# A change to a kernel

A Trainium2 kernel in raw Bass. Each change is traced through the code before it is run; then its result is given, and at the end why.

## The inputs

From the reference program:

~~~python
kernel_name = 'mk_conv_attn_hybrid_d4_conv_nchw256_r4_0a10c4'
~~~

The reference program's inputs, by name, type and shape:

~~~text
x: float32 [8, 64, 16, 16]
L0_conv_w_off: float32 [27, 64, 3, 3]
L0_conv_b_off: float32 [27]
L0_conv_w_dcn: float32 [64, 64, 3, 3]
L0_conv_b_dcn: float32 [64]
L1_conv_phi_w: float32 [24, 256]
L1_conv_phi_b: float32 [24]
L1_conv_rms_w: float32 [256]
L1_conv_alpha_pre: float32 [1]
L1_conv_alpha_post: float32 [1]
L1_conv_alpha_res: float32 [1]
L1_conv_conv_w: float32 [64, 64, 3, 3]
L1_conv_conv_b: float32 [64]
L2_attn_w_qkv: float32 [64, 1536]
L2_attn_w_proj: float32 [512, 64]
L2_attn_b_proj: float32 [64]
L2_ffn_Wg: float32 [64, 8]
L2_ffn_bg: float32 [8]
L2_ffn_W1: float32 [8, 64, 256]
L2_ffn_b1: float32 [8, 256]
L2_ffn_W2: float32 [8, 256, 64]
L2_ffn_b2: float32 [8, 64]
L3_attn_Wp: float32 [32, 64]
L3_attn_bp: float32 [32]
L3_attn_Wg: float32 [1, 32]
L3_ffn_gate_w: float32 [64, 16]
L3_ffn_gate_b: float32 [16]
L3_ffn_w1: float32 [16, 64, 128]
L3_ffn_w2: float32 [16, 64, 128]
L3_ffn_w3: float32 [16, 128, 64]
~~~

## The kernel

This version passes the check below. Parts that the changes do not touch are left out, as marked.

~~~python
from contextlib import ExitStack
import numpy as np
import concourse.bass as bass
from concourse import mybir
ALU = mybir.AluOpType
ACT = mybir.ActivationFunctionType
AX = mybir.AxisListType
F32 = mybir.dt.float32
F32R = mybir.dt.float32r
B, C, HH, WW = 8, 64, 16, 16
S = HH * WW
P = 128
# ... lines 13 to 16 left out
TAPS = 9
NOFF = 3 * TAPS
# ... lines 19 to 37 left out
CONST, NCONST = layout(("ident", P), ("pair_mean", P), ("half_mean", P), ("base", PT * 2 * TAPS), ("grid", WW),
                       ("causal", 2 * P), ("band", P), ("band_prev", P), ("sel_half", P), ("sel_image", J),
                       ("desc", E3), ("neg_half", 4), ("euler", 4), ("part_sum", 2 * NOFF), ("halves", C))
W64, NW64 = layout(("w_dcn", TAPS * C), ("conv_b", 1), ("b_dcn", 1), ("phi", STREAMS * NPHI), ("rms", STREAMS),
                   ("wg2", E2), ("wp", A3), ("wg3", E3))
WCV, NWCV = layout(("w_off", TAPS * NOFF), ("w_conv", TAPS * C))
# ... lines 44 to 51 left out
def shape_constants():
# ... lines 53 to 57 left out
    base = np.zeros((P, PT, TAPS, 2), np.float32)
    for pt in range(PT):
        s = pt * P + p
        for k in range(TAPS):
# ... lines 62 to 66 left out
    c[:, CONST["band"]] = (p[:, None] <= p[None]) & (p[:, None] > p[None] - WINDOW)
    c[:, CONST["band_prev"]] = p[:, None] - P > p[None] - WINDOW
    c[:B, CONST["sel_half"]] = np.arange(B)[:, None] // J == p[None] // C
    c[:B, CONST["sel_image"]] = np.arange(B)[:, None] % J == np.arange(J)[None]
    c[:, CONST["desc"]] = E3 - np.arange(E3)
    c[:, CONST["neg_half"]] = -0.5
    c[:, CONST["euler"]] = np.e
    c[:, CONST["part_sum"]] = (p[:, None] % (2 * NOFF) == np.arange(2 * NOFF)) & (p[:, None] < 4 * NOFF)
    c[:, CONST["halves"]] = p[:, None] % C == np.arange(C)[None]
    return c
IMAGES, STEPS = B, B * HEADS
def projections(a):
    return [("q", a, i) for i in range(HPAIRS)] + [("v", a, i) for i in range(PT)]
def on_side(name):
    return name[2] % 2 == 1
DIAG_AT, XT_AT, YA_AT = 21, (22, 29), (7, 27, 38)
DVE_HALVES = 0
GATES_AT = 4
POOL_HALVES = tuple(min(40, 2 * s) for s in range(21))
MID_INVERSE, END_INVERSE = range(2, 22), range(1, 21)
def assisted(n):
    return True
POWER_1 = 3
SPLIT_AT = (25, 33, 41)
def projections_at(a):
    return {0: (2, 3, 4, 5, 6, 7), 3: (4, 5, 5, 6, 6, 7)}.get(a, (0, 1, 2, 3, 4, 5))
def attention_fills(s):
    a, i = divmod(s, HEADS)
    out = []
    if s == GATES_AT:
        out.append(("gS", 0))
    if s == DIAG_AT:
        out.append(("cB", 0))
    if s < 2:
        out.append(("q", 0, 2 + s))
    i -= 2 * (a == 0)
    n = projections_at(a).index(i + 2 * (a == 0)) if i + 2 * (a == 0) in projections_at(a) else None
    if a + 1 < IMAGES and n is not None:
        out += projections(a + 1)[n:n + projections_at(a).count(i + 2 * (a == 0))]
    if s in YA_AT:
        out.append(("yA", YA_AT.index(s) + 1))
    if s in XT_AT:
        out.append(("xT", XT_AT.index(s) + 2))
    if i == 6 and a >= 3 and a % 2 == 1:
        out.append(("yB", (a - 3) // 2))
    if i == 7 and a >= 3 and a % 2 == 1:
        out.append(("gB", (a - 3) // 2))
    if i == 1 and a in (4, 6):
        out.append(("zB", (a - 4) // 2))
    return out
FIRST_FILLS = {0: (("zB", 2),), 1: (("tB", 0),), 2: (("tB", 1),), 4: (("tB", 2),), 5: (("yB", 3),), 6: (("gB", 3),), 7: (("zB", 3),),
               10: (("fC", 0),), 13: (("yC", 0),), 15: (("tB", 3),), 16: (("pC", 0),), 18: (("wC", 0),), 19: (("fC", 1),),
               21: (("yD", 0),), 22: (("gD", 0),), 23: (("yC", 1),), 24: (("pC", 1),), 25: (("zD", 0),), 26: (("fC", 2),),
               28: (("wC", 1),), 29: (("tD", 0),), 31: (("yD", 1),)}
SECOND_FILLS = {0: (("gD", 1),), 2: (("yC", 2), ("pC", 2),), 3: (("zD", 1), ("fC", 3),), 5: (("wC", 2),), 6: (("tD", 1),),
                8: (("yD", 2), ("gD", 2),), 9: (("zD", 2),), 11: (("yC", 3),), 12: (("pC", 3),), 13: (("fE", 0), ("tD", 2),),
                15: (("oT", 0), ("wC", 3),), 19: (("yD", 3),), 21: (("gD", 3),), 22: (("zD", 3), ("fE", 1), ("oT", 1),), 23: (("tD", 3),),
                26: (("fE", 2),), 29: (("oT", 2),)}
PAIRS2, PAIRS3 = E2 // 2, E3 // 2
UNITS2, UNITS3 = 4 * PAIRS2, 4 * PAIRS3
HID_BANKS = (0, 1, 2, 6)
OUT_BANKS = (3, 4)
SILU_BANKS = (0, 2)
V_BANKS = (1, 6, 5)
WIDE = 4
STORE_AT = 7
FIRST_PROJECTIONS = [("q", 0, 0), ("q", 0, 1), ("v", 0, 0), ("v", 0, 1)]
FILLS = [("xT", 0), ("yA", 0)] + FIRST_PROJECTIONS + [("xT", 1)]
for _s in range(STEPS):
    FILLS += attention_fills(_s)
for _fills in (FIRST_FILLS, SECOND_FILLS):
    for _n in sorted(_fills):
        FILLS += _fills[_n]
FILLS += [("fE", 3), ("oT", 3)]
TRIPLE = 3
ST_TAPS = 6
X1_AT = (5, 8)
HAT_AT = {2: (1, 0), 5: (1, 1), 9: (2, 0), 11: (2, 1), 15: (3, 0), 17: (3, 1)}
VARIANCE_AT, SQUARE_AT, MEAN_AT, POOLED_AT, LOGITS_AT = (9, 1), (9, 3), (10, 1), (10, 3), (11, 1)
HALVES = (6, 34, 38)
# ... lines 147 to 152 stand in the diff
SIDE = {name: n for n, name in enumerate(f for f in FILLS if f[0] in ("q", "v") and on_side(f))}
FILL = {name: n for n, name in enumerate(f for f in FILLS if f not in SIDE)}
FILLS = list(FILL)
def hybrid_kernel(nc, x, w64, wcv, wat, w128, wexp, rows, consts, out):
    with ExitStack() as ctx:
        def sem(name):
            return ctx.enter_context(nc.semaphore(name))
        def tensor(stack, name, *shape, dtype=F32):
            return stack.enter_context(nc.sbuf_tensor(name, [P, *shape], dtype))
        PS = ctx.enter_context(nc.psum_tensor("PS", [P, 8, 512], F32))
        def sb(name, *shape, dtype=F32):
            return tensor(ctx, name, *shape, dtype=dtype)
        cst = sb("cst", NCONST)
        wc = sb("wc", NW64)
        wk = sb("wk", NW128)
        rw = sb("rw", NROWS)
        score_arena = sb("score_arena", 9 * 384 + 648)
        w_off = score_arena[:, 2304:2790].rearrange("p (k n) -> p k n", k=TAPS)
        w_conv = score_arena[:, 1152:2304].rearrange("p (k n) -> p k n", k=TAPS)
        G2 = [score_arena[:, at:at + 648].rearrange("p (j y x) -> p j y x", j=2, y=PADW) for at in (0, 3456)]
        X = sb("X", J, S)
        X1 = sb("X1", J, S)
        stat = sb("stat", J, 6)
        mv = sb("mv", 2, J, 2)
        gmv = sb("gmv", J, 2)
        small = sb("small", 64)
        T = sb("T", NT, C)
        Y = sb("Y", NT, C)
        Y2 = sb("Y2", NT, 3 * C)
        lnst = sb("lnst", 3, NT)
        AVH = sb("AVH", 3 * 512, dtype=F32R)
        AVL = sb("AVL", 3 * 512, dtype=F32R)
        minus = AVL[:, 0:P]
        sw = sb("sw", 2 * (E2 + A3 + E3), dtype=F32R)
        coord = sb("coord", NT, 2 * TAPS)
        mask = sb("mask", NT, TAPS)
        weff = sb("weff", NPHI)
        phr = sb("phr", STREAMS, NPHI)
        PB = sb("PB", B)
        cf = sb("cf", 2, NPHI)
        ef = sb("ef", 2, NPHI)
        al = sb("al", NPHI)
        neg_one = sb("neg_one", 1)
        mh = sb("mh", 2, STREAMS, 2)
        mn = sb("mn", 2, STREAMS)
        V = sb("V", 2, 3)
        V3 = sb("V3", 2, J, 3)
        gs = sb("gs", 2, 2, 3)
        CB = sb("CB", J, 3)
        bb = sb("bb", J)
        MS, PR, PTs = (score_arena[:, o * 1152:(o + 1) * 1152].rearrange("p (u n) -> p u n", u=3) for o in range(3))
        nmx = sb("nmx", 3, 2)
        rsum = sb("rsum", 2, PT, HEADS)
        rinv = sb("rinv", 2, PT, HEADS)
        tg = sb("tg", 8, CHUNK * E3)
        gate = sb("gate", 2, NT, E3)
        PJ = sb("PJ", CHUNK, A3)
        WX = sb("WX", CHUNK, C + 1)
        wy = sb("wy", CHUNK, C)
        with ExitStack() as early:
            hats_t = tensor(early, "hats", NT, 2 * TAPS, WW)
            U = tensor(early, "U", NT, TAPS * C)
            wa = tensor(early, "wa", NWAT)
            with ExitStack() as split:
                GH = tensor(split, "GH", J, S, dtype=F32R)
                GL = tensor(split, "GL", J, S, dtype=F32R)
                DH = tensor(split, "DH", TAPS * C, dtype=F32R)
                DL = tensor(split, "DL", TAPS * C, dtype=F32R)
            st_mem = tensor(early, "st_mem", ST_TAPS * 2 * 2 * S)
            ST = st_mem[:].rearrange("p (u h t s) -> p u h t s", u=ST_TAPS, h=2, t=PT)
            with ExitStack() as first:
                G = tensor(first, "G", J, S)
                GHP = tensor(first, "GHP", J, PADW, PADW, dtype=F32R)
                GLP = tensor(first, "GLP", J, PADW, PADW, dtype=F32R)
                WO = tensor(first, "WO", TAPS, 4 * NOFF, dtype=F32R)
                OT = tensor(first, "OT", J, S)
            prods = [tensor(early, f"prod{n}", PT * 2, TRIPLE, S)[:] for n in range(3)]
        prods.append(Y2[:].rearrange("p t c -> p (t c)").rearrange("p (b k q) -> p b k q", b=2 * PT, k=TRIPLE))
        hats = hats_t[:]
        QH = sb("QH", 2, HEADS, S, dtype=F32R)
# ... lines 233 to 324 left out
        g2_ready = sem("g2_ready")
# ... lines 326 to 349 left out
        conv_ready = sem("conv_ready")
# ... lines 351 to 370 left out
        probs_ready = sem("probs_ready")
# ... lines 372 to 397 left out
        TAP_STEPS = J * TAPS
# ... lines 399 to 401 left out
        def _(sp):
# ... lines 403 to 406 left out
            for h in range(2):
                sp.dma_start(w_off[h * C:(h + 1) * C, :, h * NOFF:(h + 1) * NOFF],
                             wcv[:, WCV["w_off"]].rearrange("c (t o) -> c t o", t=TAPS)).then_inc(off_block_loaded, 16)
# ... lines 410 to 413 left out
            for h in range(2):
                sp.dma_start(w_conv[h * C:(h + 1) * C, :, h * C:(h + 1) * C],
                             wcv[:, WCV["w_conv"]].rearrange("c (t o) -> c t o", t=TAPS)).then_inc(conv_block_loaded, 16)
# ... lines 417 to 700 left out
        def _(act):
# ... lines 702 to 749 left out
                    nc.scalar.activation(mask[:], mask[:], ACT.Sigmoid).then_inc(mask_ready, 1)
                if n in (2, 4):
                    hat(0, n // 2 - 1)
            def batch_apply(b):
                act.wait_ge(x1_norm_ready, b + 1)
                for j in (2 * b, 2 * b + 1):
                    nc.scalar.activation(G2[b][:, j % 2, 1:HH + 1, 1:WW + 1], img(X1)[:, j], ACT.Identity, bias=small[:, 12 + j:13 + j],
                                         scale=small[:, 4 + j:5 + j]).then_inc(g2_ready, 1)
            def batch_exp(b):
                act.wait_ge(logits_scaled, b + 1)
                nc.scalar.activation(ef[0:B, b], ef[0:B, b], ACT.Exp).then_inc(exp_ready, 1)
            def batch_bias(b):
                if b == 0:
                    act.wait_ge(cb_ready, 1)
                    cbp = PS[:, 7, 32:36].rearrange("p (j k) -> p j k", k=2)
                else:
                    act.wait_ge(misc_filled, FILL["gS", 0] + 1)
                    cbp = PS[:, 7, 0:4].rearrange("p (j k) -> p j k", k=2)
                js = BATCHES[b]
                nc.scalar.activation(CB[:, js, 1:3], cbp, ACT.Copy).then_inc(cb_copied, 1)
                ins = nc.scalar.activation(bb[:, js], cbp[:, :, 1], ACT.Copy, scale=w_("conv_b"))
                if b == 0:
                    ins.then_inc(cb_copied, 1)
                    act.wait_ge(cb_copied, 2)
                else:
                    ins.then_inc(misc_free, 1)
                    act.wait_ge(cb_copied, 3)
                    act.wait_ge(misc_free, FILL["gS", 0] + 1)
                for j in (2 * b, 2 * b + 1):
                    nc.scalar.activation(X1[:, j], X1[:, j], ACT.Identity, bias=bb[:, j:j + 1]).then_inc(x1_biased, 1)
            act.wait_ge(pads_zeroed, 4)
            for i in range(TAP_STEPS):
                if i >= ST_TAPS:
                    act.wait_ge(tap_done, i - ST_TAPS + 1)
                for h in range(2):
                    m = 2 * i + h
                    act.wait_ge(st_ready, m + 1)
                    nc.scalar.activation(ST[:, i % ST_TAPS, h].rearrange("p t s -> p (t s)"), PS[:, T_BANKS[m % 6], :],
                                         ACT.Copy).then_inc(st_copied, 1)
                if i in HAT_AT:
                    hat(*HAT_AT[i])
                if i == ACT_LOAD:
                    nc.scalar.activation(small[:, 44:44 + J], c_("euler"), ACT.Exp).then_inc(exp_loaded, 1)
                if i == ACT_NORM:
                    batch_apply(0)
                if i == ACT_EXP:
                    batch_exp(0)
            batch_bias(0)
            def copy_av(to, ready):
                nc.scalar.activation(to[:, 0:1024].rearrange("p (a n) -> p a n", a=2), PS[:, 1:3, :], ACT.Copy).then_inc(ready, 1)
                nc.scalar.activation(to[:, 1024:1536].rearrange("p (a n) -> p a n", a=2), PS[:, 3:5, 0:256], ACT.Copy).then_inc(ready, 1)
            act.wait_ge(av_ready, 1)
            copy_av(AVH, avh_ready)
            batch_apply(1)
            nc.scalar.activation(small[:, 40:40 + J], c_("euler"), ACT.Sqrt).then_inc(table_loaded, 1)
            act.wait_ge(lnvar_ready, 1)
            nc.scalar.activation(lnst[:, 1, 0:4], lnst[:, 1, 0:4], ACT.Sqrt).then_inc(ln_sd_ready, 1)
            act.wait_ge(av_taken, 1)
            copy_av(AVL, avl_ready)
            act.wait_ge(table_loaded, 2)
            nc.scalar.activation(small[:, 44:44 + J], c_("euler"), ACT.Exp).then_inc(table_loaded, 1)
            def project(name):
                kind, a, i = name
                if on_side(name):
                    act.wait_ge(side_filled, SIDE[name] + 1)
                else:
                    act.wait_ge(misc_filled, FILL[name] + 1)
                bank = PS[:, 2 if on_side(name) else 7, :]
                if kind == "q":
                    nc.scalar.activation(QH[:, a % 2, 2 * i:2 * i + 2, :].rearrange("p g n -> p (g n)"), bank, ACT.Copy).then_inc(qh_copied, 1)
                else:
                    nc.scalar.activation(VV[:, a % 2, i, :], bank, ACT.Copy).then_inc(side_free if on_side(name) else misc_free, 1)
            def copy_probs(v):
                act.wait_ge(pT_ready, v + 1)
                if v >= 3:
                    act.wait_ge(pv_done, v - 2)
                nc.scalar.activation(PTs[:, v % 3, :], PS[:, 3 + v % 2, 0:384], ACT.Copy).then_inc(pT_copied, 1)
            for name in FIRST_PROJECTIONS:
                project(name)
            for s in range(STEPS + 1):
                if s < STEPS:
                    a, g = divmod(s, HEADS)
                    act.wait_ge(masked_ready, s + 1)
                    if s >= 3:
                        act.wait_ge(pT_ready, s - 2)
                    if g == 0 and a >= 2:
                        act.wait_ge(heads_normed, 2 * (a - 1))
                    for qt in range(PT):
                        cols = slice(0, P) if qt == 0 else slice(P, 3 * P)
                        ins = nc.scalar.activation(PR[:, s % 3, cols], MS[:, s % 3, cols], ACT.Exp, bias=nmx[:, s % 3, qt:qt + 1],
                                                   scale=-1.0, accum_out=rsum[:, a % 2, qt, g:g + 1])
                    ins.then_inc(probs_ready, 1)
                if s >= 1:
                    copy_probs(s - 1)
                if s < STEPS:
                    if s == GATES_AT:
                        batch_bias(1)
                    for name in attention_fills(s):
                        if name[0] in ("q", "v"):
                            project(name)
                if s == 0:
                    batch_exp(1)
            act.wait_ge(w128_loaded, 16)
            def tanh(c):
                act.wait_ge(misc_free, FILL["pC", c] + 1)
                nc.scalar.activation(PJ[:], PJ[:], ACT.Tanh).then_inc(tanh_done, 1)
            scaled = [0]
            def y_high(c, twice):
                scaled[0] += 1
                act.wait_ge(yn_ready, scaled[0])
                ts = slice(4 * c, 4 * c + 4)
                if twice:
                    nc.scalar.activation(Y2[:, ts].rearrange("p t (r c) -> p t r c", r=3)[:, :, 0:3:2, :].bitcast(F32R),
                                         Y[:, ts].unsqueeze(2).to_broadcast([P, CHUNK, 2, C]), ACT.Copy).then_inc(y2hi_ready, 1)
                else:
                    nc.scalar.activation(Y2[:, ts, 0:C].bitcast(F32R), Y[:, ts], ACT.Copy).then_inc(y2hi_ready, 1)
            def y_evac(name, c):
                act.wait_ge(misc_filled, FILL[name, c] + 1)
                nc.scalar.activation((YX if name[0] == "z" else YTs)[:, c * CW:(c + 1) * CW], PS[:, 7, :], ACT.Copy).then_inc(misc_free, 1)
            def output(c):
                act.wait_ge(misc_filled, FILL["oT", c] + 1)
                nc.scalar.activation(X[:, c, :], PS[:, 7, 0:2 * P], ACT.Copy).then_inc(misc_free, 1)
            turns = [0]
            def copy_rows(name, c):
                turns[0] += 1
                if turns[0] >= 3:
                    act.wait_ge(gate_stored, 16 * (turns[0] - 2))
                E = E2 if name == "tB" else E3
                act.wait_ge(misc_filled, FILL[name, c] + 1)
                nc.scalar.activation(gate_rows[0:E, c % 2], PS[0:E, 7, :], ACT.Copy).then_inc(misc_free, 1)
            for n in range(4 * UNITS2):
                u, i = divmod(n, 4)
                r = tile2(u, i)
                act.wait_ge(hid2_ready, n // 2 + 1)
                if n >= 4:
                    act.wait_ge(out2_done, (n - 4) // 2 + 1)
                nc.scalar.activation(hid[:, n % 4], PS[:, HID_BANKS[n % 4], :], ACT.Gelu,
                                     bias=wk[:, W128["b1"]][:, r:r + 1]).then_inc(gelu_done, 1)
                if n == 1:
                    y_evac("zB", 2)
                if n == 4:
                    copy_rows("tB", 0)
                if n == 9:
                    copy_rows("tB", 1)
                    y_high(3, True)
                    copy_rows("tB", 2)
                if n == 11:
                    y_evac("yB", 3)
                if n == 17:
                    y_evac("zB", 3)
                if n == 25:
                    y_high(0, False)
                if n == 27:
                    y_evac("yC", 0)
                if n == 31:
                    copy_rows("tB", 3)
                if n == 33:
                    tanh(0)
                if n == 42:
                    y_high(0, True)
                if n == 43:
                    y_evac("yD", 0)
                if n == 45:
                    y_high(1, False)
                if n == 47:
                    y_evac("yC", 1)
# ... lines 916 to 967 left out
        def _(dve):
# ... lines 969 to 1027 left out
            step(nc.vector.tensor_tensor(c_("base").rearrange("p (a k) -> p a k", a=PT), c_("base").rearrange("p (a k) -> p a k", a=PT),
                                         rw[:, ROWS["b_off"]][:, 0:2 * TAPS].unsqueeze(1).to_broadcast([P, PT, 2 * TAPS]), ALU.add))
# ... lines 1030 to 1035 left out
            for t in range(PT):
                for h in range(2):
                    nc.vector.tensor_tensor(mo[:, t, h], om[:, t, h, :, 2 * TAPS:NOFF],
                                            rw[:, ROWS["b_off"]][:, 2 * TAPS:NOFF].unsqueeze(1).to_broadcast([P, J, TAPS]),
                                            ALU.add).then_inc(mask_logits_ready, 1)
            for t in range(PT):
                for h in range(2):
                    step(nc.vector.tensor_tensor(co[:, t, h], om[:, t, h, :, 0:2 * TAPS],
                                                 c_("base").rearrange("p (a k) -> p a k", a=PT)[:, t].unsqueeze(1).to_broadcast([P, J, 2 * TAPS]), ALU.add))
# ... lines 1045 to 1051 left out
            def hat_diff(j):
                nc.vector.tensor_tensor(chunk(j), coord[:, 4 * j:4 * j + 4].rearrange("p t k -> p (t k)").unsqueeze(2).to_broadcast([P, 8 * TAPS, WW]),
                                        c_("grid").unsqueeze(1).to_broadcast([P, 8 * TAPS, WW]), ALU.subtract).then_inc(hat_diff_ready, 1)
# ... lines 1055 to 1057 left out
            def x1_add(j):
                dve.wait_ge(tap_done, TAPS * (j + 1))
# ... lines 1060 to 1133 left out
            for j in range(J):
# ... lines 1135 to 1137 left out
                step(nc.vector.tensor_tensor(hx, hx, mask[:, 4 * j:4 * j + 4].rearrange("p t k -> p (t k)").unsqueeze(2).to_broadcast([P, 4 * TAPS, WW]),
# ... lines 1139 to 1142 left out
                for t in range(TAPS // TRIPLE):
# ... lines 1144 to 1183 left out
            def add_conv(j):
                dve.wait_ge(conv_ready, j // 2 + 1)
# ... lines 1186 to 1578 left out
        def _(pe):
# ... lines 1580 to 1588 left out
            for r in range(2):
                for part, ready, image in ((0, ghp_ready, GHP), (1, glp_ready, GLP)):
                    pe.wait_ge(ready, 2 * r + 2)
                    for k in range(TAPS):
                        ky, kx = divmod(k, 3)
                        ins = mm(PS[0:4 * NOFF, 5 + r, :], WO[:, k, :], image[:, 2 * r:2 * r + 2, ky:ky + HH, kx:kx + WW],
                                 start=(part + k == 0), stop=(part == 1 and k == TAPS - 1))
# ... lines 1596 to 1621 left out
            def interpolate(v):
                j, k = divmod(v, TAPS)
# ... lines 1624 to 1628 left out
                for qt in range(PT):
                    for h in range(2):
                        ins = mm(PS[h * C:(h + 1) * C, 5 + j % 2, 0:S], U[:, 4 * j + 2 * qt + h, k * C:(k + 1) * C],
                                 ST[:, v % ST_TAPS, h, qt], start=(k + qt == 0), stop=(k + qt == TAPS))
# ... lines 1633 to 1649 left out
            def conv(r, lo, hi):
                pe.wait_ge(g2_ready, 2 * r + 2)
                for k in range(lo, hi):
                    ky, kx = divmod(k, 3)
                    ins = mm(PS[:, 5 + r, :], w_conv[:, k, :], G2[r][:, :, ky:ky + HH, kx:kx + WW], start=(k == 0), stop=(k == TAPS - 1))
                if hi == TAPS:
                    ins.then_inc(conv_ready, 1)
            for i in range(TAP_STEPS):
                j, k = divmod(i, TAPS)
# ... lines 1659 to 1678 left out
                if i in CONV_AT:
# ... lines 1680 to 1683 left out
                    conv(0, n * TAPS // len(CONV_AT), (n + 1) * TAPS // len(CONV_AT))
# ... lines 1685 to 1742 left out
                    for g in (2 * i, 2 * i + 1):
                        for r, w in enumerate((AVH, AVL)):
                            ins = mm(PS[:, bank, (g % 2) * S:(g % 2 + 1) * S], w[:, g * P:(g + 1) * P], YTs[:, a * S:(a + 1) * S],
                                     start=(r == 0), stop=(r == 1))
                else:
                    for r, w in enumerate((AVH, AVL)):
                        ins = mm(PS[:, bank, :], YTs[:, (2 * a + i) * P:(2 * a + i + 1) * P], w[:, 2 * 512:3 * 512], start=(r == 0), stop=(r == 1))
                ins.then_inc(side_filled if on_side(name) else misc_filled, 1)
            def small_projection(name, c, weight, width):
                take(name, c)
                at, n = SW[weight][0], 2 * width
                for q in range(CHUNK):
                    t = 4 * c + q
                    ins = mm(PS[:, 7, q * n:(q + 1) * n], YTs[:, t * P:(t + 1) * P], sw[:, 2 * at:2 * at + n], start=True, stop=True)
                ins.then_inc(misc_filled, 1)
            def window(c):
                pe.wait_ge(wx_ready, c + 1)
                take("wC", c)
                n = 2 * (C + 1)
                wxv = WX[:].rearrange("p (h t) c -> p t h c", t=PT)
                mm(PS[:, 7, 0:n], c_("band"), wxv[:, 0], start=True, stop=True)
                mm(PS[:, 7, n:2 * n], c_("band"), wxv[:, 1], start=True, stop=False)
                mm(PS[:, 7, n:2 * n], c_("band_prev"), wxv[:, 0], start=False, stop=True).then_inc(misc_filled, 1)
            def token_sum(name, c):
                late = name == "fE" and c == 3
                if late:
                    pe.wait_ge(acc_added, added(UNITS2 + UNITS3 - 1))
                else:
                    pe.wait_ge(acc_added, added(PAIRS2 * (c + 1) if name == "fC" else UNITS2 + PAIRS3 * (c + 1)))
                take(name, c)
                for q in range(CHUNK):
                    ins = mm(PS[:, 7, q * C:(q + 1) * C], acc[:, c % 2, q * P:(q + 1) * P], c_("halves"), start=True, stop=not late)
                    if late:
                        if q == 0:
                            pe.wait_ge(combined, UNITS2 + UNITS3)
                        ins = mm(PS[:, 7, q * C:(q + 1) * C], weighted[:, (UNITS2 + UNITS3 - 1) % 2, q * P:(q + 1) * P], c_("halves"), start=False, stop=True)
                ins.then_inc(misc_filled, 1)
            def result(c):
                pe.wait_ge(misc_free, FILL["fE", c] + 1)
                take("oT", c)
                for h in range(2):
                    t = 4 * c + 2 * h
                    ins = nc.tensor.transpose(PS[:, 7, h * P:(h + 1) * P], T[:, t:t + 2, :].rearrange("p t c -> p (t c)"), ident)
                ins.then_inc(misc_filled, 1)
            def wait_projection(name):
                if on_side(name):
                    pe.wait_ge(side_free, SIDE[name] + 1)
                else:
                    pe.wait_ge(misc_free, FILL[name] + 1)
            def scores(s):
                a, g = divmod(s, HEADS)
                if g % 2 == 0:
                    wait_projection(("q", a, g // 2))
                if s >= 2:
                    pe.wait_ge(masked_ready, s - 1)
                for qt in range(PT):
                    cols = slice(0, P) if qt == 0 else slice(P, 3 * P)
                    for r, w in enumerate((QH, QL)):
                        ins = mm(PS[:, s % 2, cols], w[:, a % 2, g, qt * P:(qt + 1) * P], YTs[:, a * S:a * S + (qt + 1) * P],
                                 start=(r == 0), stop=(r == 1))
                ins.then_inc(scores_ready, 1)
            pe.wait_ge(avh_ready, 2)
            query_weights(True)
            transpose_x(0)
            value_weights(True)
            pe.wait_ge(minus_ready, 1)
            for n, (bank, width) in enumerate(((1, 512), (2, 512), (3, 256), (4, 256))):
                at = 512 * n if n < 2 else 1024 + 256 * (n - 2)
                ins = mm(PS[:, bank, 0:width], minus, AVH[:, at:at + width], start=False, stop=True)
            ins.then_inc(av_taken, 1)
            square_means(1)
            conv(1, 0, CONV_SPLIT[0])
            transpose_y("yA", 0)
            conv(1, CONV_SPLIT[0], CONV_SPLIT[1])
            pe.wait_ge(avl_ready, 2)
            pe.wait_ge(misc_free, FILL["yA", 0] + 1)
            project(FIRST_PROJECTIONS[0])
            project(FIRST_PROJECTIONS[1])
            conv(1, CONV_SPLIT[1], CONV_SPLIT[2])
            scores(0)
            project(FIRST_PROJECTIONS[2])
# ... lines 1824 to 1830 stand in the diff
                    pe.wait_ge(probs_ready, v + 1)
                    if v >= 2:
                        pe.wait_ge(pT_copied, v - 1)
                    for k in range(3):
                        ins = nc.tensor.transpose(PS[:, 3 + v % 2, k * P:(k + 1) * P], PR[:, v % 3, k * P:(k + 1) * P], ident)
# ... lines 1836 to 1841 stand in the diff
                    if v == 4:
                        pe.wait_ge(conv_added, J)
                    if g % 4 == 0 and a >= 1:
                        pe.wait_ge(heads_normed, 2 * a - 1 + g // 4)
                    if g == 0:
                        wait_projection(("v", a, 0))
                        wait_projection(("v", a, 1))
                    pe.wait_ge(pT_copied, v + 1)
                    vh = slice(g * C, (g + 1) * C)
                    o = PS[:, 5 + g // 4, (g % 4) * P:(g % 4 + 1) * P]
                    mm(o[:, 0:C], PTs[:, v % 3, 0:P], VV[:, a % 2, 0, vh], start=True, stop=True)
                    mm(o[:, C:P], PTs[:, v % 3, P:2 * P], VV[:, a % 2, 0, vh], start=True, stop=False)
                    mm(o[:, C:P], PTs[:, v % 3, 2 * P:3 * P], VV[:, a % 2, 1, vh], start=False, stop=True).then_inc(pv_done, 1)
                if s < STEPS:
                    for what in attention_fills(s):
                        if what[0] in ("q", "v"):
                            project(what)
                        elif what[0] in ("yA", "yB", "zB"):
                            transpose_y(*what)
                        elif what[0] == "xT":
                            transpose_x(what[1])
                        elif what[0] == "gS":
                            pe.wait_ge(v3_ready, 2)
                            take(*what)
                            mm(PS[:, 7, 0:4].rearrange("p (j k) -> p j k", k=2), spread, V3[0:B, 1, BATCHES[1], 1:3], start=True,
                               stop=True).then_inc(misc_filled, 1)
                        elif what[0] == "cB":
                            pe.wait_ge(v3_diag_ready, 2)
                            take(*what)
                            mm(PS[:, 7, 0:2], spread, V3[0:B, 1, BATCHES[1], 0], start=True, stop=True).then_inc(misc_filled, 1)
                        else:
                            pe.wait_ge(swl_ready, 3)
                            small_projection(*what, "wg2", E2)
            def more(what):
                kind, c = what
                if kind in ("yB", "yC", "yD", "zB", "zD"):
                    transpose_y(kind, c)
                elif kind == "gB":
                    small_projection(kind, c, "wg2", E2)
                elif kind == "pC":
                    small_projection(kind, c, "wp", A3)
                elif kind == "gD":
                    small_projection(kind, c, "wg3", E3)
                elif kind == "wC":
                    window(c)
                elif kind in ("tB", "tD"):
                    gate_turn(kind, c)
                elif kind in ("fC", "fE"):
                    token_sum(kind, c)
                else:
                    result(c)
            def gate_turn(name, c):
                m, E = (0, E2) if name == "tB" else (1, E3)
                pe.wait_ge(gate_ready, 4 * m + c + 1)
                take(name, c)
                for q in range(CHUNK):
                    ins = mm(PS[0:E, 7, q * P:(q + 1) * P], gate[:, m, 4 * c + q, 0:E], ident, start=True, stop=True)
                ins.then_inc(misc_filled, 1)
            def split_pair(banks, m, tiles, c):
                cs = slice(c * CW, (c + 1) * CW)
                for k, (w, ys) in enumerate(((WH, (YTs, YX)), (WL, (YTs, YX)), (WH, (YX, YTs)))):
                    for i in range(2):
                        hs = slice(i * C, (i + 1) * C)
                        ins = mm(PS[:, banks[i], :], w[hs, m, tiles[i] * P:(tiles[i] + 1) * P], ys[i][hs, cs], start=(k == 0), stop=(k == 2))
                return ins
            def first_out(q):
                u, ht = divmod(q, 2)
                if ht == 0 and u >= 2:
                    pe.wait_ge(combined, u - 1)
                pe.wait_ge(gelu_done, 2 * q + 2)
                for i in range(2):
                    r = tile2(u, 2 * ht + i)
                    ins = mm(PS[i * C:(i + 1) * C, OUT_BANKS[u % 2], :], wk[:, W128["w2_2"]][:, r * C:(r + 1) * C],
                             hid[:, (2 * q + i) % 4], start=(ht == 0), stop=(ht == 1))
                ins.then_inc(out2_done, 1)
            def second_out(r):
                u = UNITS2 + r
                pe.wait_ge(combined, u - 1)
                pe.wait_ge(prod3_done, 2 * r + 2)
                for i in range(2):
# ... lines 1922 to 2008 left out
~~~

## The check

Each version is built for the chip and then run in the instruction-level simulator with its race detector on. The run must end, and the outputs must be finite and agree with the reference within bounds. A version can fail by a data race, a semaphore race, a deadlock, NaN or inf, wrong values, a read of memory that it has not written, or a refusal by the build. The simulator fills memory that was never written with NaN and refuses most reads of bytes that still belong to an earlier tile.

## Change 1, to the kernel above

~~~diff
--- before.py
+++ after.py
@@ -147,6 +147,7 @@
 PE_GROUP, PE_SQUARE, PE_COEF = 23, 26, 29
 CONV_AT = (33, 34, 35)
 CONV_SPLIT = (3, 4, 5)
+CONV_STEPS = (5, 6, 7, 8, 9)
 ACT_LOAD, ACT_NORM, ACT_EXP = 24, 26, 28
 U_ACT = (0, 1, 2, 4, 6, 8, 9, 10, 11, 12, 14)
 U_DVE = (3, 5, 7, 13, 15)
@@ -1824,7 +1825,6 @@
             project(FIRST_PROJECTIONS[3])
             coefficients(1)
             transpose_x(1)
-            conv(1, CONV_SPLIT[2], TAPS)
             for s in range(STEPS + 2):
                 if 1 <= s <= STEPS:
                     v = s - 1
@@ -1836,6 +1836,8 @@
                     ins.then_inc(pT_ready, 1)
                 if s + 1 < STEPS:
                     scores(s + 1)
+                if s < len(CONV_STEPS) - 1:
+                    conv(1, CONV_STEPS[s], CONV_STEPS[s + 1])
                 if s >= 2:
                     v = s - 2
                     a, g = divmod(v, HEADS)
~~~

### Trace

1. The diff, hunk by hunk.
 - Hunk 1 adds `CONV_STEPS = (5, 6, 7, 8, 9)`, a Python constant.
 - Hunk 2 removes `conv(1, CONV_SPLIT[2], TAPS)` (taps 5 to 8) from before the attention loop on PE. It touches bank 6, `w_conv`, `G2[1]` and `conv_ready`.
 - Hunk 3 adds one tap per trip at s = 0..3, after `scores(s + 1)` and before the PV block. The same memory and semaphore are touched.

2. Are all taps still issued once? s=0 gives conv(1,5,6), s=1 (6,7), s=2 (7,8), s=3 (8,9). With the earlier splits 0-3, 3-4 and 4-5, taps 0..8 each appear once. `start` is true only at k=0 and `stop` only at k=8. `hi == TAPS` holds only at s=3, so `conv_ready` still gains one increment. The count is intact.

3. Does another group disturb bank 6 while the accumulation is open? Inside the loop, scores use banks 0 and 1, transposes 3 and 4, projections 2 and 7. PV uses `5 + g // 4`, which is bank 5 for v=0..3 and bank 6 from v=4 at s=6, behind `pe.wait_ge(conv_added, J)`. The last tap is at s=3. A `start` in another bank does not clear bank 6 bits, since the Trainium skill's PSUM page limits the cleared zero region to the output's own bank. Bank 6 is clean.

4. Are the inputs still alive? `G2[1]` lies at `score_arena` 3456:4104. `MS, PR, PTs` take 0:1152, 1152:2304 and 2304:3456, so G2[1] is untouched by them. But `w_conv = score_arena[:, 1152:2304]` is exactly the range of `PR`. Nine taps of 128 columns: taps 0-2 are PR slot 0, taps 3-5 slot 1, taps 6-8 slot 2.

5. How was that safe before? PR slot 0 is written at s=0 after `masked_ready` 1, which needs scores(0). Taps 0-4 precede scores(0) in PE order, so slot 0's weights had been read. PR slots 1 and 2 need scores(1) and scores(2), and both followed all nine taps. The Trainium skill's TensorE page states that MATMULs complete in program order, so `scores_ready` 2 covered the weight reads. No other wait was required.

6. First moved trip, s=0: PE issues `scores(1)`, whose last matmul raises `scores_ready` to 2, and then tap 5. Tap 5 reads 1152+640 .. 1152+768, which is slot 1, columns 256:384. ACT at s=1 waits `masked_ready` 2, and `s >= 3` is false, so there is no `pT_ready` wait. It then writes `PR[:, 1, 128:384]`. `copy_probs(0)` comes only after that exp. Does `batch_exp(1)` at s=0 help? It waits `logits_scaled` 2, and `coefficients(1)` was issued before the loop, so nothing printed ties it to tap 5. PE's tap 5 read and ACT's write overlap with no printed edge between them.

7. Second trip, s=1: `scores(2)` comes first, then tap 6, reading slot 2 columns 0:128. ACT's s=2 exp for qt=0 writes those columns after `masked_ready` 3, which follows scores(2). Unordered again. Tap 7 at s=2 reads slot 2 columns 128:256; PE has waited only for `probs_ready` 2 there. Same condition.

8. Last trip, s=3: PE first waits `probs_ready` 3, so PR(2) has already been written. Tap 8 then reads slot 2 columns 256:384, which hold probabilities rather than weights. This is ordered and certainly wrong numerically, but it comes later than tap 5.

9. Could DVE close the hazard? One way would be for it to wait for `conv_ready` 2 before raising `masked_ready` to 2. The position of `add_conv(2)` in DVE's queue is left out. If it stood before the mask of one of the first few steps, PE at s=1, 2 or 3 would wait for `probs_ready` while `conv_ready` 2 comes only at s=3, a cycle. The old code did not need that placement, because step 5 gives the order without it. It only has to be done before v=4.

10. Weighing: the printed lines show unordered accesses between w_conv reads and PR writes, first at tap 5 against PR(1), then taps 6 and 7. Wrong values from tap 8 follow later. A deadlock depends on hidden DVE order. The forecast is a data race over the SBUF bytes shared by `w_conv` and `PR`.

Verdict before the run: it fails with a data race (chance of passing: 4 in 100).

### Result

The version failed with a data race.

~~~text
RaceCondition: Single-core race (core 0)
WRITE(score_arena) without proper synchronization with prior op READ(score_arena) which is PE instruction #686, but this WRITE is only synchronized with PE instructions through #678.
Prior Instruction I-5264 :  PE Matmult wait:S[g2_ready]>=4 out=[dt.float32@PS_set+3072:[[4096, 128], [1, 512]]] in=[dt.float32@score_arena_set+3493:[[4104, 128], [324, 2], [18, 16], [1, 16]], dt.float32@score_arena_set+2048:[[4104, 128], [1, 128]]] start_tensor_calc=False stop_tensor_calc=False tile_size=(128, 128) tile_position=(0, 0) 
Current Instruction I-1247 : ACT Activation out=[dt.float32@score_arena_set+2048:[[4104, 128], [1, 256]], dt.float32@rsum_set+10:[[32, 128], [1, 1]]] in=[dt.float32@score_arena_set+896:[[4104, 128], [1, 256]], dt.float32@nmx_set+5:[[6, 128], [1, 1]], -1, 0] func=ActivationFunctionType.Exp  update:S[probs_ready]++1
~~~

## Trying a fix

Step 7's last case: READ 2048 is 1152 + 7 * 128, tap 7 in trip 2; the WRITE is PR slot 2, qt 1, at s=2. `CONV_STEPS` set it off. Taps 7 and 8 must precede trip 1's `("q", 0, 3)` projection, whose `side_filled` ACT awaits before s=2.

~~~diff
--- before.py
+++ after.py
@@ -148,5 +148,5 @@
 CONV_AT = (33, 34, 35)
 CONV_SPLIT = (3, 4, 5)
-CONV_STEPS = (5, 6, 7, 8, 9)
+CONV_STEPS = (5, 7, 9)
 ACT_LOAD, ACT_NORM, ACT_EXP = 24, 26, 28
 U_ACT = (0, 1, 2, 4, 6, 8, 9, 10, 11, 12, 14)
~~~

Taps 5 and 6 run in trip 0 before `("q", 0, 2)`, taps 7 and 8 in trip 1 before `("q", 0, 3)`. ACT waits for those fills at s=0 and s=1, ahead of PR slots 1 and 2. `conv_ready` still rises once, at trip 1. A cycle through DVE is unlikely: the reported write reached s=2 without an edge from tap 7, so `masked_ready` 3 did not need `conv_ready` 2. Chance of passing: 93 in 100.

The patched version passed the check.

The run confirms that taps 7 and 8, issued in trip 1 ahead of the `("q", 0, 3)` fill, leave no race with ACT's s=2 exp; the patched version was not run on a chip. The one-line patch cures the fault and adds no wait. It gives up part of the spreading: two trips carry two taps each, where the change used four trips. The order now rests on those projections keeping their places.

## Why change 1 failed

Reading a buffer on one engine before another engine overwrites it needs a semaphore edge behind the last read. The Trainium skill's page "Trainium Architecture — The Big Picture" calls unsynchronized concurrent access to the same memory a hazard, and the message reports that the WRITE lacks this edge. Before the change, `scores(1)` and `scores(2)`, issued behind all nine taps, gave that edge through `masked_ready`. After it, tap 7 follows `scores(2)` and the `("q", 0, 3)` fill in PE order, so these edges no longer cover its read of 2048:2176 before the s=2 exp, and the message shows that no other edge does.

A chip could be harmed too: with no semaphore ordering PE and ACT here, tap 7 may read probabilities in place of weights.

The trace in hindsight. Step 4's overlap of `w_conv` and `PR` decided it, with step 7's mention of tap 7.

Step 6 is right that `batch_exp(1)` gives no tie, but its conclusion is false: "overlap with no printed edge between them". ACT's s=0 trip waits `misc_filled` for `("q", 0, 2)`, issued after tap 5.

Step 7 is false on tap 6: "Unordered again". The `side_filled` wait for `("q", 0, 3)` orders it before exp s=2.

Step 10 is false: "first at tap 5 against PR(1), then taps 6 and 7". Of these three, only tap 7 races.

Step 8's second fault, tap 8 reading 2176:2304 after the exp, holds by the code but was not reached in the run. The patched version lacks it, issuing tap 8 at s=1.

Step 9's cycle rested on left-out DVE lines. The race report speaks against it: had `masked_ready` 3 needed `conv_ready` 2, the s=2 exp would have been ordered behind tap 7. The step's `masked_ready` count of 2 follows step 6's error: for the write that races with tap 7 the count is 3.

To carry over. When a read of an aliased buffer moves later in its engine's queue, list every wait that the overwriting engine passes before its write, projections included, and follow each through the other engines. Then check that at least one of them is satisfied only after the moved read has completed.
